# A change to a kernel

A Trainium2 kernel in raw Bass. Each change is traced through the code before it is run; then its result is given, and at the end why.

## The inputs

The reference program's inputs, by name, type and shape:

~~~text
x: float32 [8, 56, 256]
ctx_1024: float32 [8, 1500, 128]
mask_BxS2_bf1: bool [8, 1500]
L0_xattn_Wq: float32 [256, 2048]
L0_xattn_Wk: float32 [128, 2048]
L0_xattn_Wv: float32 [128, 2048]
L0_xattn_Wo: float32 [2048, 256]
L0_xattn_gq: float32 [128]
L0_xattn_gk: float32 [128]
L0_ffn_w_fc: float32 [1024, 256]
L0_ffn_w_proj: float32 [256, 1024]
L1_xattn_Wq: float32 [256, 2048]
L1_xattn_Wk: float32 [128, 1024]
L1_xattn_Wv: float32 [128, 1024]
L1_xattn_Wo: float32 [2048, 256]
L1_ffn_gate_w: float32 [8, 256]
L1_ffn_w_gate: float32 [8, 256, 176]
L1_ffn_w_up: float32 [8, 256, 176]
L1_ffn_w_down: float32 [8, 176, 256]
L1_ffn_sw_gate: float32 [256, 352]
L1_ffn_sw_up: float32 [256, 352]
L1_ffn_sw_down: float32 [352, 256]
~~~

## The kernel

This version passes the check below. Parts that the changes do not touch are left out, as marked.

~~~python
# ... lines 1 to 3 stand in the diff
ALU = mybir.AluOpType
ACT = mybir.ActivationFunctionType
AX = mybir.AxisListType
F32 = mybir.dt.float32
F16 = mybir.dt.float16
U8 = mybir.dt.uint8
B, SQ, DM = 8, 56, 256
SK, CD = 1500, 128
# ... lines 12 to 18 stand in the diff
HU = 8
QU = HU * SQ
QJ = QU // TP
NU = B * H // HU
SW = KT * QU
# ... lines 24 to 26 left out
IT = 88
# ... lines 28 to 33 stand in the diff
        return
    eng.wait_ge(sem, value)
def build(nc, x, ctx, mask, Wq0, Wk0, Wv0, Wo0, gq, gk, w_fc, w_proj,
          Wq1, Wk1, Wv1, Wo1, gate_w, w_gate, w_up, w_down, sw_gate, sw_up, sw_down, out):
    with ExitStack() as st:
        def sb(name, shape, dt=F32):
            return st.enter_context(nc.sbuf_tensor(name, shape, dt))
        def ps(name, shape, dt=F32):
# ... lines 42 to 73 stand in the diff
        mv = sb("mv", [TP, NT, 2])
        lnv = sb("lnv", [TP, NT])
        lnr = sb("lnr", [TP, NT])
# ... lines 77 to 80 left out
        wsum = sb("wsum", [128, 2])
        gam = sb("gam", [128, 2])
        thr = sb("thr", [128, 2, 2])
        amx = sb("amx", [TP, NT])
# ... lines 85 to 90 stand in the diff
            return (0, 2)[u % 2] if l == 0 else u % 3
        wq_sb = S0[:, 0:KK * H * HD].rearrange("p (k n) -> p k n", k=KK)
        qn = S0[0:TP, 4096:5120]
# ... lines 94 to 108 left out
        wfc_sb = wbuf[:, 0:2048].rearrange("p (o d) -> p o d", o=FO)
        wpj_sb = wbuf[:, 2048:4096].rearrange("p (o d) -> p o d", o=KK)
        t_fc = wbuf[:, 4096:5120].bitcast(F16).rearrange("p (o d) -> p o d", o=FO)
# ... lines 112 to 118 stand in the diff
        zT = S1[:, 3584:3584 + 896].bitcast(F16).rearrange("p (l k t) -> p l k t", l=2, k=KK)
        hbuf = qk_flat.bitcast(F32)[0:TP, 0:NT * FF] \
# ... lines 121 to 134 left out
        rsm = moe[0:TP, 8532:8536]
# ... lines 136 to 142 stand in the diff
        pk = ps("pk", [128, 2, 1024])
        praw = ps("praw", [128, 2, 512])
        pA = ps("pA", [128, 512])
        pB = ps("pB", [128, 512])
# ... lines 147 to 152 stand in the diff
        ld_ctx = [sem(f"ld_ctx{b}") for b in range(B)]
# ... lines 154 to 156 left out
        idz, consts, chain, pchain = sem("idz"), sem("consts"), sem("chain"), sem("pchain")
# ... lines 158 to 163 stand in the diff
                                                                sem("qn_ready"), sem("qT_ps"), sem("qT_ready"))
        qk_ps, qk_hi, qk_lo = sem("qk_ps"), sem("qk_hi"), sem("qk_lo")
        k_ps, k_sq, k_red, k_var, k_rstd = sem("k_ps"), sem("k_sq"), sem("k_red"), sem("k_var"), sem("k_rstd")
        k_ln, k_r0, k_newton = sem("k_ln"), sem("k_r0"), sem("k_newton")
        mask_ready, mbias_ready, ctx_masked = sem("mask_ready"), sem("mbias_ready"), sem("ctx_masked")
        class Attn:
            def __init__(self, l):
                self.raw = sem(f"raw{l}")
                self.score = sem(f"score{l}")
                self.mstep = sem(f"mstep{l}")
                self.maccT = sem(f"maccT{l}")
                self.mcol = sem(f"mcol{l}")
                self.mbc = sem(f"mbc{l}")
# ... lines 177 to 186 stand in the diff
                self.y = sem(f"y{l}")
                self.x = sem(f"x{l}")
        at = [Attn(0), Attn(1)]
        wabs, wsum_ps, gam_ready, tern, ternT_ps, ternT = (sem("wabs"), sem("wsum_ps"), sem("gam_ready"),
# ... lines 191 to 194 left out
        gwT_ps, gwT_ready, lg_ps, lg_sub, lg_exp, comb_ready = (sem("gwT_ps"), sem("gwT_ready"), sem("lg_ps"),
# ... lines 196 to 202 stand in the diff
            xv = x.rearrange("b s d -> (b s) d").rearrange("(j p) d -> p j d", p=TP)
# ... lines 204 to 235 stand in the diff
                sp.dma_start(wg_sb[:, e], w_gate[e].rearrange("(k p) i -> p k i", p=128)).then_inc(ld_moe, 16)
                sp.dma_start(wu_sb[:, e], w_up[e].rearrange("(k p) i -> p k i", p=128)).then_inc(ld_moe, 16)
# ... lines 238 to 244 stand in the diff
            wait(sp, ye_used, NT * (E + 1))
            sp.dma_start(ov, x_sb[:, :, :]).then_inc(stored, 16)
            sp.wait_ge(stored, 16)
        @block.gpsimd
        def _(pool):
            pool.memset(ident[:, :], 0.0).then_inc(idz, 1)
            pool.memset(ident16[:, :], 0.0).then_inc(idz, 1)
            pool.wait_ge(idz, 2)
            for m in (ident, ident16):
# ... lines 254 to 261 stand in the diff
            ln_pow(0)
# ... lines 263 to 298 stand in the diff
            pool.affine_select(out=tri, in_=tri, compare_op=ALU.is_gt, fill=0.0, base=0,
                               pattern=[[1, E], [-1, E]], channel_multiplier=0).then_inc(tri_ready, 1)
            ln_pow(5)
        @block.tensor
        def _(pe):
            def transpose(out_, in_, idn):
                k = in_.shape[0]
                return pe.transpose(out_, in_, idn[0:k, 0:k])
            def stream_T(n, ready, count):
                wait(pe, ready, count)
                for k in range(KK):
# ... lines 310 to 316 stand in the diff
                for i in range(4):
                    h = 4 * q + i
                    mm = transpose(bank[q % 2][:, i * 128:(i + 1) * 128], wk_sb[:, h * 128:(h + 1) * 128], ident)
                mm.then_inc(wkT_ps, 1)
            def context_T(b):
                pe.wait_ge(ld_ctx[b], 16)
                for q in range(3):
# ... lines 324 to 330 stand in the diff
                for i in range(HU):
# ... lines 332 to 369 left out
            def keys(b, g, before=None):
                u = 2 * b + g
                for t in range(KT):
                    if before:
                        before(t)
                    wait(pe, k_sq, u * KT + t - 1)
                    for n in range(2):
                        o = pk[0:KP, t % 2, n * 512:(n + 1) * 512]
                        c0 = g * 1024 + n * 512
                        for i, (lc, lw) in enumerate(((0, 0), (0, 1), (1, 0))):
                            mm = pe.matmul(o, ctxT[:, lc, b, t, :], wk16[:, lw, c0:c0 + 512],
                                           start=(i == 0), stop=(i == 2))
                    mm.then_inc(k_ps, 1)
# ... lines 383 to 392 left out
            def max_T(l, u):
                a = at[l]
                pe.wait_ge(a.mstep, (KT - 1) * (u + 1))
                for j in range(QJ):
                    mm = transpose(pA[0:TP, j * KP:(j + 1) * KP], macc[:, j * TP:(j + 1) * TP], ident)
                mm.then_inc(a.maccT, 1)
            def max_spread(l, u):
# ... lines 400 to 456 stand in the diff
            with pe.Fori(1, B - 1) as b:
                for g in range(2):
                    step0(b, g, None)
# ... lines 460 to 468 stand in the diff
                pe.wait_ge(ld_wvo[l], 32)
                for h in range(H + 1):
# ... lines 471 to 477 left out
                    if h > 0:
# ... lines 479 to 485 left out
                        if h == H:
# ... lines 487 to 494 stand in the diff
            for q in range(8):
# ... lines 496 to 553 left out
                fold(1, g)
# ... lines 555 to 587 stand in the diff
                mm = transpose(pA[:, k * E:(k + 1) * E], gw_sb[:, k * 128:(k + 1) * 128], ident)
            mm.then_inc(gwT_ps, 1)
            pe.wait_ge(at[1].x, NT)
# ... lines 591 to 622 left out
        def _(act):
# ... lines 624 to 636 left out
            def fold_hi(l, g):
                for i in range(HU):
                    n = l * H + g * HU + i
                    act.wait_ge(qk_ps, n + 1)
                    act.activation(qk[:, :, g, 0, i * SQ:(i + 1) * SQ],
                                   fold_bank(l, n).rearrange("p (b q) -> p b q", b=B),
                                   ACT.Copy).then_inc(qk_hi, 1)
            for g in range(2):
                for j in range(NT):
                    i = g * NT + j
                    act.wait_ge(q_ps, i + 1)
# ... lines 648 to 653 stand in the diff
                        if g == 1 and j == 0 and n == 0:
                            act.wait_ge(qk_ps, HU)
                        pt = pA if n == 0 else pB
                        act.activation(qT[0][:, 4 * n:4 * n + 4, j * TP:(j + 1) * TP],
                                       pt[:, 0:4 * TP].rearrange("p (h t) -> p h t", h=4),
                                       ACT.Copy).then_inc(qT_ready, 1)
                if g == 0:
                    fold_hi(0, 0)
            def square(u, t):
# ... lines 663 to 680 stand in the diff
                act.wait_ge(k_ln, u + 1)
                act.activation(krstd[:, :, :], ktmp[:, :, :], ACT.Exp, scale=-0.5).then_inc(k_r0, 1)
            act.wait_ge(wkT_ps, 4)
            act.wait_ge(wk_lo, 1)
            for t in range(KT):
                square(0, t)
            key_r0(0)
# ... lines 688 to 702 stand in the diff
                step0(0, g, g)
            with act.Fori(1, B - 1) as b:
                for g in range(2):
                    step0(b, g, None)
# ... lines 707 to 716 stand in the diff
                    act.wait_ge(a.oT_ps, h + 1)
                    act.activation(oT[l][:, h % 2, :], praw[:, h % 2, 0:TOK], ACT.Copy).then_inc(a.oT, 1)
# ... lines 719 to 738 left out
            for g in range(2):
                for i in range(HU):
# ... lines 741 to 744 left out
                    act.activation(qT[1][:, i, :], bank[m % 2][:, 0:TOK], ACT.Copy).then_inc(qT_ready, 1)
                fold_hi(1, g)
            def step1(b, g, mb, slot, n):
# ... lines 748 to 775 stand in the diff
                act.activation(xnT[:, k, :], bank[2 + k][:, 0:TOK], ACT.Copy).then_inc(xnT_ready, 1)
            act.wait_ge(lg_sub, 1)
            act.activation(ex, lg, ACT.Exp).then_inc(lg_exp, 1)
# ... lines 779 to 783 left out
        def _(dve):
# ... lines 785 to 832 left out
            for g in range(2):
                for j in range(NT):
# ... lines 835 to 841 left out
                    dve.tensor_tensor(qn.rearrange("p (h d) -> p h d", h=HU),
                                      pk[0:TP, i % 2, :].rearrange("p (h d) -> p h d", h=HU),
                                      qrstd[:, :].unsqueeze(2).broadcast_to([TP, HU, HD]),
                                      ALU.mult).then_inc(qn_ready, 1)
                if g == 0:
                    fold_lo(0, 0)
# ... lines 848 to 854 stand in the diff
                dve.tensor_reduce(ssq[:, t, :], sq[0:KP, t % 2, :].rearrange("p (h d) -> p h d", h=HU),
                                  AX.X, ALU.add).then_inc(k_red, 1)
            def key_var(u):
                dve.wait_ge(k_red, KT * (u + 1))
                dve.tensor_scalar(ssq[:, :, :], ssq[:, :, :], 1.0 / 256.0, HD * 1e-5, ALU.mult,
                                  ALU.add).then_inc(k_var, 1)
# ... lines 861 to 870 left out
            def max_col(l, u):
                a = at[l]
                dve.wait_ge(a.maccT, u + 1)
                dve.tensor_reduce(mcol[:, :], pA[0:TP, 0:QJ * KP].rearrange("p (j s) -> p j s", j=QJ), AX.X,
                                  ALU.max).then_inc(a.mcol, 1)
            def subtract(l, u, slot, c):
# ... lines 877 to 898 stand in the diff
                dve.scalar_tensor_tensor(out=t, in0=r0, scalar=-0.5, in1=r0, op0=ALU.mult,
                                         op1=ALU.mult).then_inc(k_newton, 1)
                dve.wait_ge(k_newton, 2 * u + 1)
                dve.tensor_tensor(t, t, v, ALU.mult).then_inc(k_newton, 1)
# ... lines 903 to 910 left out
            def step0(b, g, n):
                a, u = at[0], 2 * b + g
                s = tiles(slot_of(0, g)).rearrange("p t (h q) -> p t h q", h=HU)
                dve.wait_ge(k_rstd, u + 1)
# ... lines 915 to 927 stand in the diff
# ... lines 928 to 932 left out
                for t in range(m, KT):
# ... lines 934 to 942 stand in the diff
            with dve.Fori(1, B - 1) as b:
                for g in range(2):
# ... lines 945 to 952 stand in the diff
                    dve.tensor_tensor(x_sb[:, j, :], bank[j][0:TP, 0:DM], x_sb[:, j, :],
                                      ALU.add).then_inc(at[l].x, 1)
                dve.wait_ge(at[l].x, NT)
            dve.wait_ge(wsum_ps, 1)
# ... lines 957 to 1022 left out
            for q in range(2):
                dve.wait_ge(wkT_ps, 5 + q)
                dve.tensor_copy(wkT[1][:, 4 * q:4 * q + 4, :],
                                (pA if q == 0 else pB)[:, :].rearrange("p (h c) -> p h c", h=4)).then_inc(wkT_ready, 1)
            normalise(4, x_sb, xn, 1e-5, xn_ready)
            for g in range(2):
# ... lines 1029 to 1054 stand in the diff
            dve.tensor_copy(gwT, pA[:, 0:KK * E].rearrange("p (k e) -> p k e", k=KK)).then_inc(gwT_ready, 1)
# ... lines 1056 to 1058 left out
            dve.tensor_tensor(lg, pl, rmx.unsqueeze(2).broadcast_to([TP, NT, E]), ALU.subtract).then_inc(lg_sub, 1)
# ... lines 1060 to 1111 left out
~~~

## The check

Each version is built for the chip and then run in the instruction-level simulator with its race detector on. The run must end, and the outputs must be finite and agree with the reference within bounds. A version can fail by a data race, a semaphore race, a deadlock, NaN or inf, wrong values, a read of memory that it has not written, or a refusal by the build. The simulator fills memory that was never written with NaN and refuses most reads of bytes that still belong to an earlier tile.

## Change 1, to the kernel above

~~~diff
--- before.py
+++ after.py
@@ -1,3 +1,4 @@
+import math
 from contextlib import ExitStack
 import concourse.bass as bass
 from concourse import mybir
@@ -12,7 +13,6 @@
 H, HD = 16, 128
 KV1 = 8
 KP, KT = 125, 12
-CW = CD + 1
 NT, TP = 4, 112
 TOK = NT * TP
 KK = DM // 128
@@ -28,6 +28,10 @@
 NHT = E * EI // IT
 NST = 2 * EI // IT
 EXPG = 3
+NC = KT // EXPG
+CH = EXPG * QU
+NSC = 2
+SHIFT = 11 * math.log(2.0)
 NEG = -1.0e30
 def wait(eng, sem, value):
     if isinstance(value, int) and value <= 0:
@@ -42,32 +46,38 @@
             return st.enter_context(nc.psum_tensor(name, shape, dt))
         def sem(name):
             return st.enter_context(nc.semaphore(name))
-        ctx_flat = sb("ctx_sb", [128, B * KT * CW])[:, :]
-        ctx_sb = ctx_flat.rearrange("p (b t c) -> p b t c", b=B, t=KT)
+        ctx_flat = sb("ctx16", [128, B * 2 * KT * CD], F16)[:, :]
+        ctx16 = ctx_flat.rearrange("p (b l t c) -> p b l t c", b=B, l=2, t=KT)
         ctxT_flat = sb("ctxT", [128, 2 * B * KT * KP], F16)[:, :]
         ctxT = ctxT_flat.rearrange("p (l b t n) -> p l b t n", l=2, b=B, t=KT)
         S_flat = sb("S", [128, 2 * SW])[:, :]
         S = S_flat.rearrange("p (r n) -> p r n", r=2)
         qk_flat = sb("qk", [128, B * 2 * 2 * QU], F16)[:, :]
-        qk = qk_flat.rearrange("p (b g l n) -> p b g l n", b=B, g=2, l=2)
-        acT = qk_flat.bitcast(F32).rearrange("p (b g n) -> p b g n", b=B, g=2)
+        qk = qk_flat.rearrange("p (g b l n) -> p b g l n", b=B, g=2, l=2)
+        acT = qk_flat.bitcast(F32).rearrange("p (g b n) -> p b g n", b=B, g=2)
+        stage = qk_flat.bitcast(F32)[:, B * QU:B * QU + 2 * KT * CD].rearrange("p (r t c) -> p r t c", r=2, t=KT)
         wbuf = sb("wbuf", [128, 6144])
         x_sb = sb("x_sb", [TP, NT, DM])
-        xn = sb("xn", [TP, NT, DM])
+        xn_flat = sb("xn", [128, NT * DM])[:, :]
+        xn = xn_flat[0:TP].rearrange("p (j d) -> p j d", j=NT)
         xnT = sb("xnT", [128, KK, TOK])
         ident = sb("ident", [128, 128])
         ident16 = sb("ident16", [128, 128], F16)
+        ones = sb("ones", [128, 128])
+        ones16 = sb("ones16", [128, 128], F16)
         macc = sb("macc", [KP, QU])
         msp = sb("msp", [KP, QU])
         mcol = sb("mcol", [TP, QJ])
-        acn = xn[:, 0:2, :].rearrange("p j d -> p (j d)").rearrange("p (j c) -> p j c", c=CD)
-        rden = sb("rden", [TP, QJ])
-        ssq = sb("ssq", [KP, KT, HU])
-        krstd = sb("krstd", [KP, KT, HU])
-        ktmp = sb("ktmp", [KP, KT, HU])
+        dacc = xn_flat[0:KP, 0:QU]
+        rden = xn_flat[:, QU:2 * QU]
+        ssq, krstd, ktmp = [t.rearrange("p (t h) -> p t h", t=KT) for t in (
+            xnT[0:KP, :, :].rearrange("p k n -> p (k n)")[:, CH // 2:CH // 2 + KT * HU],
+            xnT[0:KP, :, :].rearrange("p k n -> p (k n)")[:, CH // 2 + KT * HU:CH // 2 + 2 * KT * HU],
+            wbuf[0:KP, SW + CH // 2:SW + CH // 2 + KT * HU])]
         mask_u8 = sb("mask_u8", [KP, B, KT], U8)
         mask_f = sb("mask_f", [KP, B, KT])
-        half_bias = sb("half_bias", [KP, B, KT])
+        half_bias = sb("half_bias", [KP, B + 3, KT])
+        shift = sb("shift", [128, 1])
         mbias = sb("mbias", [KP, 3, KT])
         mhalf = sb("mhalf", [128, 1])
         stats = sb("stats", [TP, NT, 2, 6])
@@ -85,6 +95,13 @@
         namx = sb("namx", [TP, NT])
         S0, S1 = S[:, 0, :], S[:, 1, :]
         slots = [S0, S1, wbuf[:, 0:SW]]
+        p_hi = [wbuf[0:KP, SW:SW + CH // 2].bitcast(F16).rearrange("p (t n) -> p t n", t=EXPG),
+                xnT[0:KP, :, :].rearrange("p k n -> p (k n)")[:, 0:CH // 2].bitcast(F16)
+                .rearrange("p (t n) -> p t n", t=EXPG)]
+        def chunk(slot, c):
+            return slots[slot][0:KP, c * CH:(c + 1) * CH].rearrange("p (t n) -> p t n", t=EXPG)
+        def p_lo(slot, c):
+            return slots[slot][0:KP, c * CH:c * CH + CH // 2].bitcast(F16).rearrange("p (t n) -> p t n", t=EXPG)
         def tiles(slot):
             return slots[slot][0:KP].rearrange("p (t n) -> p t n", t=KT)
         def slot_of(l, u):
@@ -112,7 +129,6 @@
         t_pj = wbuf[:, 5120:6144].bitcast(F16).rearrange("p (o d) -> p o d", o=KK)
         tneg = S0[:, 2944:3968].bitcast(F16)
         wabs_out = S0[:, 3968:4992].bitcast(F16)
-        ones = S0[:, 4992:5120]
         fcT = wbuf[:, 0:1024].bitcast(F16).rearrange("p (k n) -> p k n", k=KK)
         pjT = wbuf[:, 1024:2048].bitcast(F16).rearrange("p (o n) -> p o n", o=FO)
         hT16 = S1[:, 0:3584].bitcast(F16).rearrange("p (l o t) -> p l o t", l=2, o=FO)
@@ -136,7 +152,7 @@
         gt = moe[0:TP, 8600:8856].rearrange("p (j a b) -> p j a b", j=NT, a=E)
         eq = moe[0:TP, 8856:9112].rearrange("p (j a b) -> p j a b", j=NT, a=E)
         tri = moe[0:TP, 9112:9176].rearrange("p (a b) -> p a b", a=E)
-        wd_sb = ctx_flat[0:IT, 0:(NHT + NST) * DM] \
+        wd_sb = ctx_flat.bitcast(F32)[0:IT, 0:(NHT + NST) * DM] \
             .rearrange("p (n d) -> p n d", d=DM)
         hT = S_flat[0:IT, 0:(NHT + NST) * TOK] \
             .rearrange("p (n t) -> p n t", t=TOK)
@@ -147,6 +163,9 @@
         pA16 = pA[:, :].bitcast(F16)
         pB16 = pB[:, :].bitcast(F16)
         bank = [pk[:, 0, 0:512], pk[:, 0, 512:1024], pk[:, 1, 0:512], pk[:, 1, 512:1024]]
+        PV0, DEN0 = pB[:, 0:QU], pA[:, 0:QU]
+        def banks1(g):
+            return bank[g][:, 0:QU], bank[2 + g][:, 0:QU]
         def fold_bank(l, n):
             return (praw[:, n % 2, :] if l == 0 or n % 4 < 2 else (pA, pB)[n % 2][:, :])[:, 0:TOK]
         ld_x, ld_g, ld_wk, ld_wq, ld_mask = sem("ld_x"), sem("ld_g"), sem("ld_wk"), sem("ld_wq"), sem("ld_mask")
@@ -158,6 +177,7 @@
         ln_var, ln_rstd, xn_ready, xnT_ps, xnT_ready = (sem("ln_var"), sem("ln_rstd"), sem("xn_ready"),
                                                         sem("xnT_ps"), sem("xnT_ready"))
         ctxT_ps, ctxT_hi, ctxT_lo = sem("ctxT_ps"), sem("ctxT_hi"), sem("ctxT_lo")
+        ctx_hi, ctx_lo = sem("ctx_hi"), sem("ctx_lo")
         wk_hi, wk_lo, wkT_ps, wkT_ready, g_ready = (sem("wk_hi"), sem("wk_lo"), sem("wkT_ps"),
                                                     sem("wkT_ready"), sem("g_ready"))
         q_ps, q_sq, q_var, q_rstd, qn_ready, qT_ps, qT_ready = (sem("q_ps"), sem("q_sq"), sem("q_var"), sem("q_rstd"),
@@ -177,10 +197,11 @@
                 self.msp = sem(f"msp{l}")
                 self.sub = sem(f"sub{l}")
                 self.exp = sem(f"exp{l}")
+                self.hi = sem(f"hi{l}")
+                self.dsum = sem(f"dsum{l}")
+                self.lo = sem(f"lo{l}")
                 self.pv = sem(f"pv{l}")
                 self.rden = sem(f"rden{l}")
-                self.acn = sem(f"acn{l}")
-                self.acTps = sem(f"acTps{l}")
                 self.ac = sem(f"ac{l}")
                 self.oT_ps = sem(f"oT_ps{l}")
                 self.oT = sem(f"oT{l}")
@@ -196,7 +217,7 @@
             sem("lg_sub"), sem("lg_exp"), sem("comb_ready"))
         gu_ps, silu, moeh, ye_ps, ye_used, tri_ready = (sem("gu_ps"), sem("silu"), sem("moeh"), sem("ye_ps"),
                                                        sem("ye_used"), sem("tri_ready"))
-        ones_ready, stored = sem("ones_ready"), sem("stored")
+        stored = sem("stored")
         block = st.enter_context(nc.Block())
         @block.sync
         def _(sp):
@@ -204,32 +225,35 @@
             cv = ctx.rearrange("b (p t) c -> p b t c", t=KT)
             sp.dma_start(x_sb[:, :, :], xv).then_inc(ld_x, 16)
             sp.dma_start(wk_sb, Wk0).then_inc(ld_wk, 16)
-            sp.dma_start(ctx_sb[0:KP, 0, :, 0:CD], cv[:, 0]).then_inc(ld_ctx[0], 16)
+            sp.dma_start(stage[0:KP, 0], cv[:, 0]).then_inc(ld_ctx[0], 16)
             sp.dma_start(wq_sb, Wq0.rearrange("(k p) n -> p k n", p=128)).then_inc(ld_wq, 16)
             sp.dma_start(g2[:, 0:1], gq.rearrange("(d a) -> d a", a=1)).then_inc(ld_g, 16)
             sp.dma_start(g2[:, 1:2], gk.rearrange("(d a) -> d a", a=1)).then_inc(ld_g, 16)
-            for b in range(1, B):
-                sp.dma_start(ctx_sb[0:KP, b, :, 0:CD], cv[:, b]).then_inc(ld_ctx[b], 16)
+            sp.dma_start(stage[0:KP, 1], cv[:, 1]).then_inc(ld_ctx[1], 16)
             sp.dma_start(mask_u8[:, :, :], mask.rearrange("b (p t) -> p b t", t=KT)).then_inc(ld_mask, 16)
+            for b in range(2, B):
+                wait(sp, ctxT_ps, 3 * (b - 1))
+                wait(sp, ctx_lo, b - 1)
+                sp.dma_start(stage[0:KP, b % 2], cv[:, b]).then_inc(ld_ctx[b], 16)
             wait(sp, k_ps, NU * KT)
             wait(sp, k_red, NU * KT)
             sp.dma_start(wv_sb, Wv0.rearrange("c (h d) -> c h d", h=H)).then_inc(ld_wvo[0], 16)
             wo0_v = Wo0.rearrange("(h d) n -> d h n", h=H)
             sp.dma_start(wo_lo, wo0_v[:, 0:HU, :]).then_inc(ld_wvo[0], 16)
-            wait(sp, at[0].pv, 2 * (NU - 1))
+            wait(sp, at[0].pv, NC * (NU - 1))
             sp.dma_start(wo_hi[0], wo0_v[:, HU:H, :]).then_inc(ld_wo_hi[0], 16)
-            wait(sp, at[0].pv, 2 * NU)
+            wait(sp, at[0].pv, NC * NU)
             sp.dma_start(wfc_sb, w_fc.rearrange("(o p) d -> p o d", p=128)).then_inc(ld_ffn, 16)
             sp.dma_start(wpj_sb, w_proj.rearrange("(o p) d -> p o d", p=128)).then_inc(ld_ffn, 16)
             wait(sp, at[0].y, 1)
             wait(sp, tern, 2)
             sp.dma_start(wk1_sb, Wk1).then_inc(ld_wk1, 16)
             sp.dma_start(wq_sb, Wq1.rearrange("(k p) n -> p k n", p=128)).then_inc(ld_wq1, 16)
-            wait(sp, at[1].pv, 2 * (NU - 2))
+            wait(sp, at[1].pv, NC * (NU - 2))
             sp.dma_start(wv_sb[:, 0:KV1, :], Wv1.rearrange("c (h d) -> c h d", h=KV1)).then_inc(ld_wvo[1], 16)
             wo1_v = Wo1.rearrange("(h d) n -> d h n", h=H)
             sp.dma_start(wo_lo, wo1_v[:, 0:HU, :]).then_inc(ld_wvo[1], 16)
-            wait(sp, at[1].pv, 2 * (NU - 1))
+            wait(sp, at[1].pv, NC * (NU - 1))
             sp.dma_start(wo_hi[1], wo1_v[:, HU:H, :]).then_inc(ld_wo_hi[1], 16)
             wait(sp, at[1].raw, NU * KT)
             for e in range(E):
@@ -238,7 +262,7 @@
             sp.dma_start(sg_sb, sw_gate.rearrange("(k p) i -> p k i", p=128)).then_inc(ld_moe, 16)
             sp.dma_start(su_sb, sw_up.rearrange("(k p) i -> p k i", p=128)).then_inc(ld_moe, 16)
             sp.dma_start(gw_sb, gate_w).then_inc(ld_moe, 16)
-            wait(sp, at[1].pv, 2 * NU)
+            wait(sp, at[1].pv, NC * NU)
             sp.dma_start(wd_sb[:, 0:NHT, :], w_down.rearrange("e (a p) d -> p (e a) d", p=IT)).then_inc(ld_wd, 16)
             sp.dma_start(wd_sb[:, NHT:NHT + NST, :], sw_down.rearrange("(a p) d -> p a d", p=IT)).then_inc(ld_wd, 16)
             ov = out.rearrange("b s d -> (b s) d").rearrange("(j p) d -> p j d", p=TP)
@@ -254,8 +278,11 @@
                 pool.affine_select(out=m[:, :], in_=m[:, :], compare_op=ALU.not_equal, fill=1.0, base=0,
                                    pattern=[[-1, 128]], channel_multiplier=1).then_inc(consts, 1)
             pool.memset(mhalf[:, :], -0.5).then_inc(consts, 1)
-            pool.memset(ctx_sb[0:KP, :, :, CD:CW], 1.0).then_inc(consts, 1)
-            pool.wait_ge(consts, 4)
+            pool.memset(ones[:, :], 1.0).then_inc(consts, 1)
+            pool.memset(ones16[:, :], 1.0).then_inc(consts, 1)
+            pool.memset(shift[:, :], SHIFT).then_inc(consts, 1)
+            pool.memset(half_bias[:, B:B + 3, :], 0.0).then_inc(consts, 1)
+            pool.wait_ge(consts, 7)
             def ln_pow(n):
                 pool.wait_ge(ln_var, n + 1)
                 pool.tensor_tensor(lnr[:, :], lnv[:, :], mhalf[0:TP, :].broadcast_to([TP, NT]), ALU.pow).then_inc(ln_rstd, 1)
@@ -263,36 +290,79 @@
             for i in range(2 * NT):
                 pool.wait_ge(q_var, i + 1)
                 pool.tensor_tensor(qrstd[:, :], qvar[:, :], mhalf[0:TP, :].broadcast_to([TP, HU]), ALU.pow).then_inc(q_rstd, 1)
-            def subtract0(u, slot):
-                a = at[0]
-                pool.wait_ge(a.msp, u + 1)
-                for c in range(KT // EXPG):
-                    s = tiles(slot)[:, c * EXPG:(c + 1) * EXPG, :]
-                    pool.tensor_tensor(s, s, msp[:, :].unsqueeze(1).broadcast_to([KP, EXPG, QU]),
-                                       ALU.subtract).then_inc(a.sub, 1)
-            def batch1(b, mb, first):
-                if not first:
-                    pool.wait_ge(at[1].score, 2 * KT * (b - 2) + 1)
+                pool.wait_ge(ctx_hi, i + 1)
+                pool.tensor_tensor(ctx16[0:KP, i, 1], stage[0:KP, i % 2], ctx16[0:KP, i, 0],
+                                   ALU.subtract).then_inc(ctx_lo, 1)
+            def subtract0(u, slot, c):
+                pool.tensor_tensor(chunk(slot, c), chunk(slot, c),
+                                   msp[:, :].unsqueeze(1).broadcast_to([KP, EXPG, QU]),
+                                   ALU.subtract).then_inc(at[0].sub, 1)
+            def sum_weights(l, u, slot, c, first):
+                a, s = at[l], chunk(slot, c)
+                pool.wait_ge(a.exp, NC * u + c + 1)
+                steps = (NSC * EXPG - 1) * u
+                for t in range(EXPG):
+                    i = c * EXPG + t
+                    if i == 0:
+                        continue
+                    if i == 1:
+                        if not first:
+                            pool.wait_ge(a.pv, NC * u - (0 if l == 0 else NC - 1 - NSC))
+                    else:
+                        pool.wait_ge(a.dsum, steps + i - 1)
+                    pool.tensor_tensor(dacc, s[:, 0, :] if i == 1 else dacc, s[:, t, :], ALU.add).then_inc(a.dsum, 1)
+            def low_halves(l, u, slot, c):
+                a = at[l]
+                pool.wait_ge(a.hi, NC * u + c + 1)
+                if c < NSC:
+                    pool.wait_ge(a.dsum, (NSC * EXPG - 1) * u + c * EXPG + EXPG - 1)
+                pool.tensor_tensor(p_lo(slot, c), chunk(slot, c), p_hi[c % 2], ALU.subtract).then_inc(a.lo, 1)
+            def unit0(u, slot, first):
+                pool.wait_ge(at[0].msp, u + 1)
+                subtract0(u, slot, 0)
+                for c in range(NC):
+                    if c + 1 < NC:
+                        subtract0(u, slot, c + 1)
+                    if c < NSC:
+                        sum_weights(0, u, slot, c, first)
+                    low_halves(0, u, slot, c)
+            for g in range(2):
+                unit0(g, slot_of(0, g), g == 0)
+            with pool.Fori(1, B) as b:
+                for g in range(2):
+                    unit0(2 * b + g, slot_of(0, g), False)
+            pool.wait_ge(at[0].pv, NC * NU)
+            pool.wait_ge(mask_ready, 2)
+            def mask_context(b):
+                for l in range(2):
+                    pool.tensor_tensor(ctx16[0:KP, b, l], ctx16[0:KP, b, l],
+                                       mask_f[:, b, :].unsqueeze(2).broadcast_to([KP, KT, CD]),
+                                       ALU.mult).then_inc(ctx_masked, 1)
+            with pool.Fori(0, 5) as b:
+                mask_context(b)
+            for n in range(1, 5):
+                ln_pow(n)
+            with pool.Fori(5, B) as b:
+                mask_context(b)
+            def mask_bias(b, mb):
                 pool.tensor_tensor(mbias[:, mb, :], half_bias[:, b, :], half_bias[:, b, :],
                                    ALU.add).then_inc(mbias_ready, 1)
-                pool.tensor_tensor(ctx_sb[0:KP, b, :, :], ctx_sb[0:KP, b, :, :],
-                                   mask_f[:, b, :].unsqueeze(2).broadcast_to([KP, KT, CW]),
-                                   ALU.mult).then_inc(ctx_masked, 1)
-            for g in range(2):
-                subtract0(g, slot_of(0, g))
-            with pool.Fori(1, B) as b:
-                for g in range(2):
-                    subtract0(2 * b + g, slot_of(0, g))
-            wait(pool, at[0].pv, 2 * (NU - 1))
-            pool.memset(ones, 1.0).then_inc(ones_ready, 1)
-            for n in range(1, 5):
-                ln_pow(n)
-            pool.wait_ge(mask_ready, 2)
-            for b in range(2):
-                batch1(b, b, True)
+            def unit1(b, g, mb, slot, first=False):
+                u = 2 * b + g
+                for c in range(NC):
+                    if c < NSC:
+                        sum_weights(1, u, slot, c, first)
+                    low_halves(1, u, slot, c)
+                if g == 1:
+                    pool.wait_ge(at[1].score, KT * (u + 1))
+                    mask_bias(b + 3, mb)
+            for b in range(3):
+                mask_bias(b, b)
+            for u in range(4):
+                unit1(u // 2, u % 2, u // 2, slot_of(1, u), u == 0)
             with pool.Fori(0, 2) as i:
-                for k in range(3):
-                    batch1(3 * i + 2 + k, (2 + k) % 3, False)
+                for k in range(6):
+                    unit1(3 * i + 2 + k // 2, k % 2, (2 + k // 2) % 3, slot_of(1, 4 + k))
             pool.wait_ge(at[1].raw, NU * KT)
             pool.memset(tri, 1.0).then_inc(pchain, 1)
             pool.wait_ge(pchain, 1)
@@ -310,7 +380,7 @@
                     for j in range(NT):
                         mm = transpose(bank[2 + k][:, j * TP:(j + 1) * TP], xn[:, j, k * 128:(k + 1) * 128], ident)
                     mm.then_inc(xnT_ps, 1)
-            pe.wait_ge(consts, 4)
+            pe.wait_ge(consts, 7)
             pe.wait_ge(ld_wk, 16)
             for q in range(4):
                 wait(pe, wkT_ready, q - 1)
@@ -324,7 +394,7 @@
                     n = 3 * b + q
                     wait(pe, ctxT_lo, n - 1)
                     for i in range(4):
-                        mm = transpose(praw[:, n % 2, i * KP:(i + 1) * KP], ctx_sb[0:KP, b, 4 * q + i, 0:CD], ident)
+                        mm = transpose(praw[:, n % 2, i * KP:(i + 1) * KP], stage[0:KP, b % 2, 4 * q + i, :], ident)
                     mm.then_inc(ctxT_ps, 1)
             stream_T(0, xn_ready, NT)
             def fold(l, g):
@@ -400,57 +470,68 @@
                 a = at[l]
                 pe.wait_ge(a.mcol, u + 1)
                 for j in range(QJ):
-                    mm = pe.transpose(pA[0:KP, j * TP:(j + 1) * TP], mcol[:, j:j + 1].broadcast_to([TP, KP]),
+                    mm = pe.transpose((pA, pB)[l][0:KP, j * TP:(j + 1) * TP], mcol[:, j:j + 1].broadcast_to([TP, KP]),
                                       ident[0:TP, 0:TP])
                 mm.then_inc(a.mbc, 1)
-            def attend(l, b, g, slot, outs, between=None):
+            def weights(l, slot, c, den, stop):
+                for t in range(EXPG):
+                    pe.matmul(den, ones16[0:KP, :], p_hi[c % 2][:, t, :], start=False, stop=False)
+                    mm = pe.matmul(den, ones16[0:KP, :], p_lo(slot, c)[:, t, :], start=False,
+                                   stop=stop and t == EXPG - 1)
+                return mm
+            def attend(l, b, g, slot, c, pv, den, last=False):
                 a, u = at[l], 2 * b + g
-                s = tiles(slot)
-                for c in range(2):
-                    if l == 0 and c == 0:
-                        wait(pe, a.msp, u + 1)
-                    if l == 0 and c == 1:
-                        wait(pe, a.ac, u)
-                    if l == 1:
-                        wait(pe, a.acn, 2 * u + c - 1)
-                    for j in range(2):
-                        for t in range(KT):
-                            if c == 0 and j == 0 and t % EXPG == 0:
-                                pe.wait_ge(a.exp, u * (KT // EXPG) + t // EXPG + 1)
-                            q = 2 * c + j
-                            mm = pe.matmul(outs[c][0:TP, j * CW:(j + 1) * CW], s[:, t, q * TP:(q + 1) * TP],
-                                           ctx_sb[0:KP, b, t, :], start=(t == 0), stop=(t == KT - 1))
-                    mm.then_inc(a.pv, 1)
-                    if c == 0 and between:
-                        between()
-            def attended_T(l, u):
-                a = at[l]
-                pe.wait_ge(a.acn, 2 * u + 2)
-                wait(pe, a.ac, u)
-                for j in range(QJ):
-                    mm = transpose(pB[:, j * TP:(j + 1) * TP], acn[:, j, :], ident)
-                mm.then_inc(a.acTps, 1)
+                if c == 0:
+                    wait(pe, a.ac, u - l)
+                pe.wait_ge(a.hi, NC * u + c + 1)
+                for t in range(EXPG):
+                    for lc in range(2):
+                        pe.matmul(pv, ctx16[0:KP, b, lc, EXPG * c + t, :], p_hi[c % 2][:, t, :],
+                                  start=(c == 0 and t == 0 and lc == 0), stop=False)
+                pe.wait_ge(a.lo, NC * u + c + 1)
+                for t in range(EXPG):
+                    mm = pe.matmul(pv, ctx16[0:KP, b, 0, EXPG * c + t, :], p_lo(slot, c)[:, t, :],
+                                   start=False, stop=(c == NC - 1 and t == EXPG - 1))
+                if c == (NC - 1 if l == 0 else NSC):
+                    if l == 0:
+                        wait(pe, a.msp, (NU if last else u + 2))
+                    pe.wait_ge(a.dsum, (NSC * EXPG - 1) * (u + 1))
+                    pe.matmul(den, ones[0:KP, :], dacc, start=True, stop=False)
+                if l == 1 and c >= NSC:
+                    mm = weights(l, slot, c, den, c == NC - 1)
+                if l == 0 and c == NC - 1:
+                    for d in range(NSC, NC):
+                        mm = weights(l, slot, d, den, d == NC - 1)
+                mm.then_inc(a.pv, 1)
             pe.wait_ge(wk_lo, 1)
             pe.wait_ge(qn_ready, 2 * NT)
             keys(0, 0)
             pe.wait_ge(qT_ready, 4 * NT)
             fold(0, 1)
             pe.wait_ge(qk_lo, H)
+            pe.wait_ge(ctx_lo, B)
             def step0(b, g, n):
                 u = 2 * b + g
+                bp, gp = (b, 0) if g == 1 else (b - 1, 1)
                 def in_scores(t):
                     if t == 3 and n != 0:
                         max_spread(0, u - 1)
-                    if t == 8 and n not in (0, 1):
-                        attended_T(0, u - 2)
+                    if t == 7 and n not in (0, 1):
+                        attend(0, b - 1, g, slot_of(0, g), NC - 1, PV0, DEN0)
+                def in_keys(t):
+                    if t in (4, 9) and n != 0:
+                        attend(0, bp, gp, slot_of(0, gp), t // 5, PV0, DEN0)
                 scores(0, b, g, in_scores)
                 if n != -1:
                     bn, gn = (b, 1) if g == 0 else (b + 1, 0)
-                    keys(bn, gn)
+                    keys(bn, gn, in_keys)
+                else:
+                    in_keys(4)
+                    in_keys(9)
                 if n != 0:
-                    bp, gp = (b, 0) if g == 1 else (b - 1, 1)
-                    attend(0, bp, gp, slot_of(0, gp), (pA, pB))
-                    pe.wait_ge(at[0].acn, 2 * u - 1)
+                    attend(0, bp, gp, slot_of(0, gp), 2, PV0, DEN0)
+                    if n != 1:
+                        pe.wait_ge(at[0].rden, u - 1)
                 max_T(0, u)
             for g in range(2):
                 step0(0, g, g)
@@ -460,9 +541,11 @@
             step0(B - 1, 0, None)
             step0(B - 1, 1, -1)
             max_spread(0, NU - 1)
-            attended_T(0, NU - 2)
-            attend(0, B - 1, 1, slot_of(0, 1), (pA, pB))
-            attended_T(0, NU - 1)
+            attend(0, B - 1, 0, slot_of(0, 0), NC - 1, PV0, DEN0)
+            for c in range(NC):
+                if c == NC - 1:
+                    pe.wait_ge(at[0].rden, NU - 1)
+                attend(0, B - 1, 1, slot_of(0, 1), c, PV0, DEN0, last=True)
             def project(l):
                 a = at[l]
                 pe.wait_ge(a.ac, NU)
@@ -487,8 +570,7 @@
                             mm.then_inc(a.y, 1)
                     if l == 0 and h == HU:
                         pe.wait_ge(wabs, 2)
-                        pe.wait_ge(ones_ready, 1)
-                        pe.matmul(pA[:, 0:2], ones, wsum[:, :], start=True, stop=True).then_inc(wsum_ps, 1)
+                        pe.matmul(pA[:, 0:2], ones[:, :], wsum[:, :], start=True, stop=True).then_inc(wsum_ps, 1)
             project(0)
             pe.wait_ge(gam_ready, 1)
             pe.wait_ge(tern, 2)
@@ -555,33 +637,32 @@
             pe.wait_ge(qk_lo, 2 * H)
             def step1(b, g, slot, n):
                 u = 2 * b + g
+                ba = b - 1 if n < 9 else pe.snap(b - 1, min_val=0, max_val=B - 1)
                 def in_scores(t):
-                    if t == 3 and n >= 1:
+                    if t == 2 and n >= 1:
+                        max_T(1, u - 1)
+                    if t == 5 and n >= 1:
+                        if n >= 2:
+                            pe.wait_ge(at[1].sub, NC * (u - 1))
                         max_spread(1, u - 1)
-                    if t == 8 and n >= 3:
-                        attended_T(1, u - 3)
+                    if t > 0 and t % EXPG == 0 and n >= 2:
+                        attend(1, ba, g, (slot + 1) % 3, t // EXPG - 1, *banks1(g))
                 scores(1, b, g, in_scores)
-                def between():
-                    if n >= 1:
-                        pe.wait_ge(at[1].sub, 4 * u)
-                    max_T(1, u)
                 if n >= 2:
-                    pe.wait_ge(ctx_masked, b)
-                    attend(1, b - 1, g, (slot + 1) % 3, (bank[0], bank[1]), between)
-                else:
-                    between()
+                    attend(1, ba, g, (slot + 1) % 3, NC - 1, *banks1(g))
             for u in range(4):
                 step1(u // 2, u % 2, slot_of(1, u), u)
             with pe.Fori(0, 2) as i:
                 for k in range(6):
                     step1(3 * i + 2 + k // 2, k % 2, slot_of(1, 4 + k), 9)
-            max_spread(1, NU - 1)
-            attended_T(1, NU - 3)
-            pe.wait_ge(ctx_masked, B)
-            attend(1, B - 1, 0, slot_of(1, NU - 2), (bank[0], bank[1]))
-            attended_T(1, NU - 2)
-            attend(1, B - 1, 1, slot_of(1, NU - 1), (bank[0], bank[1]))
-            attended_T(1, NU - 1)
+            max_T(1, NU - 1)
+            for c in range(NC):
+                attend(1, B - 1, 0, slot_of(1, NU - 2), c, *banks1(0))
+                if c == 0:
+                    pe.wait_ge(at[1].sub, NC * (NU - 1))
+                    max_spread(1, NU - 1)
+            for c in range(NC):
+                attend(1, B - 1, 1, slot_of(1, NU - 1), c, *banks1(1))
             project(1)
             pe.wait_ge(ld_moe, 16 * (2 * E + 3))
             for k in range(KK):
@@ -648,6 +729,7 @@
                     wait(act, q_var, i)
                     act.activation(qsq, pk[0:TP, i % 2, :], ACT.Square).then_inc(q_sq, 1)
                     context_hi(i)
+                    act.activation(ctx16[0:KP, i, 0], stage[0:KP, i % 2], ACT.Copy).then_inc(ctx_hi, 1)
                     for n in range(2):
                         m = 2 * i + n
                         act.wait_ge(qT_ps, m + 1)
@@ -663,18 +745,17 @@
                 act.wait_ge(k_ps, u * KT + t + 1)
                 wait(act, k_red, u * KT + t - 1)
                 act.activation(sq[0:KP, t % 2, :], pk[0:KP, t % 2, :], ACT.Square).then_inc(k_sq, 1)
-            def exps(l, u, slot, c):
+            def exps(l, u, slot, c, first=False):
                 a = at[l]
-                act.wait_ge(a.sub, u * (KT // EXPG) + c + 1)
-                s = slots[slot][0:KP, c * EXPG * QU:(c + 1) * EXPG * QU]
-                act.activation(s, s, ACT.Exp).then_inc(a.exp, 1)
+                act.wait_ge(a.sub, u * NC + c + 1)
+                act.activation(chunk(slot, c), chunk(slot, c), ACT.Exp, bias=shift[0:KP, :]).then_inc(a.exp, 1)
+                if not first or c > 1:
+                    act.wait_ge(a.pv, NC * u + (max(0, c - 1) if l == 0 else c - 1))
+                act.wait_ge(a.exp, u * NC + c + 1)
+                act.activation(p_hi[c % 2], chunk(slot, c), ACT.Copy).then_inc(a.hi, 1)
             def copy_max(u):
                 act.wait_ge(at[0].mbc, u + 1)
                 act.activation(msp[:, :], pA[0:KP, 0:QU], ACT.Copy).then_inc(at[0].msp, 1)
-            def store_ac(l, b, g):
-                a, u = at[l], 2 * b + g
-                act.wait_ge(a.acTps, u + 1)
-                act.activation(acT[:, b, g, :], pB[:, 0:QU], ACT.Copy).then_inc(a.ac, 1)
             def key_r0(u):
                 act.wait_ge(k_var, u + 1)
                 act.activation(ktmp[:, :, :], ssq[:, :, :], ACT.Ln).then_inc(k_ln, 1)
@@ -688,15 +769,17 @@
             fold_hi(0, 1)
             def step0(b, g, n):
                 u = 2 * b + g
+                def exps0(c):
+                    if n != 0:
+                        exps(0, u - 1, slot_of(0, 1 - g), c, n == 1)
                 if n != 0:
                     copy_max(u - 1)
-                if n not in (0, 1):
-                    store_ac(0, b - 1, g)
+                exps0(0)
                 for t in range(KT):
                     if n != -1:
                         square(u + 1, t)
-                    if n != 0 and t % 3 == 2:
-                        exps(0, u - 1, slot_of(0, 1 - g), t // 3)
+                    if t in (1, 6, 10):
+                        exps0((1, 6, 10).index(t) + 1)
                 if n != -1:
                     key_r0(u + 1)
             for g in range(2):
@@ -707,10 +790,8 @@
             step0(B - 1, 0, None)
             step0(B - 1, 1, -1)
             copy_max(NU - 1)
-            store_ac(0, B - 1, 0)
-            for c in range(KT // EXPG):
+            for c in range(NC):
                 exps(0, NU - 1, slot_of(0, 1), c)
-            store_ac(0, B - 1, 1)
             def project(l):
                 a = at[l]
                 for h in range(H):
@@ -748,28 +829,27 @@
                 a, u = at[1], 2 * b + g
                 if g == 0:
                     act.wait_ge(mbias_ready, b + 1)
-                if n >= 3:
-                    act.wait_ge(a.pv, 2 * (u - 2))
                 for t in range(KT):
+                    if n >= 3 and t % EXPG == 0:
+                        act.wait_ge(a.pv, NC * (u - 3) + t // EXPG + 1)
                     act.wait_ge(a.raw, u * KT + t + 1)
                     act.activation(tiles(slot)[:, t, :], praw[0:KP, t % 2, 0:QU], ACT.Identity,
                                    bias=mbias[:, mb, t:t + 1], scale=float(HD) ** -0.5).then_inc(a.score, 1)
-                if n >= 3:
-                    bp, gp = (b - 1, 0) if g == 1 else (b - 2, 1)
-                    store_ac(1, bp, gp)
-                if n >= 1:
-                    for c in range(KT // EXPG):
-                        exps(1, u - 1, (slot + 2) % 3, c)
+                    if t % EXPG == EXPG - 1:
+                        c = t // EXPG
+                        if c < NC - 1 and n >= 2:
+                            exps(1, u - 2, (slot + 1) % 3, c + 1, n == 2)
+                        if c == NC - 1 and n >= 1:
+                            exps(1, u - 1, (slot + 2) % 3, 0, n == 1)
             for u in range(4):
                 step1(u // 2, u % 2, u // 2, slot_of(1, u), u)
             with act.Fori(0, 2) as i:
                 for k in range(6):
                     step1(3 * i + 2 + k // 2, k % 2, (2 + k // 2) % 3, slot_of(1, 4 + k), 9)
-            store_ac(1, B - 2, 1)
-            for c in range(KT // EXPG):
+            for c in range(1, NC):
+                exps(1, NU - 2, slot_of(1, NU - 2), c)
+            for c in range(NC):
                 exps(1, NU - 1, slot_of(1, NU - 1), c)
-            store_ac(1, B - 1, 0)
-            store_ac(1, B - 1, 1)
             project(1)
             for k in range(KK):
                 act.wait_ge(xnT_ps, 3 * KK + k + 1)
@@ -848,7 +928,7 @@
             dve.wait_ge(ld_mask, 16)
             dve.tensor_copy(mask_f[:, :, :], mask_u8[:, :, :]).then_inc(mask_ready, 1)
             dve.wait_ge(mask_ready, 1)
-            dve.tensor_scalar(half_bias[:, :, :], mask_f[:, :, :], -NEG / 2, NEG / 2, ALU.mult,
+            dve.tensor_scalar(half_bias[:, 0:B, :], mask_f[:, :, :], -NEG / 2, NEG / 2, ALU.mult,
                               ALU.add).then_inc(mask_ready, 1)
             def key_sum(u, t):
                 dve.wait_ge(k_sq, u * KT + t + 1)
@@ -877,22 +957,15 @@
                 a = at[l]
                 if c == 0:
                     dve.wait_ge(a.mbc, u + 1)
-                s = tiles(slot)[:, c * EXPG:(c + 1) * EXPG, :]
-                dve.tensor_tensor(s, s, pA[0:KP, 0:QU].unsqueeze(1).broadcast_to([KP, EXPG, QU]),
+                s = chunk(slot, c)
+                dve.tensor_tensor(s, s, pB[0:KP, 0:QU].unsqueeze(1).broadcast_to([KP, EXPG, QU]),
                                   ALU.subtract).then_inc(a.sub, 1)
-            def finish(l, u, outs, c):
-                a = at[l]
-                dve.wait_ge(a.pv, 2 * u + c + 1)
-                v = outs[c][0:TP, 0:2 * CW].rearrange("p (j c) -> p j c", j=2)
-                if c == 0:
-                    wait(dve, a.acTps, u)
-                r = rden[:, 2 * c:2 * c + 2]
-                dve.tensor_scalar(r, v[:, :, CD], 1e-30, None, ALU.max).then_inc(a.rden, 1)
-                dve.wait_ge(a.rden, 4 * u + 2 * c + 1)
-                dve.reciprocal(r, r).then_inc(a.rden, 1)
-                dve.wait_ge(a.rden, 4 * u + 2 * c + 2)
-                dve.tensor_tensor(acn[:, 2 * c:2 * c + 2, :], v[:, :, 0:CD],
-                                  r.unsqueeze(2).broadcast_to([TP, 2, CD]), ALU.mult).then_inc(a.acn, 1)
+            def finish(l, b, g, pv, den):
+                a, u = at[l], 2 * b + g
+                dve.wait_ge(a.pv, NC * (u + 1))
+                dve.reciprocal(rden, den).then_inc(a.rden, 1)
+                dve.wait_ge(a.rden, u + 1)
+                dve.tensor_tensor(acT[:, b, g, :], pv, rden, ALU.mult).then_inc(a.ac, 1)
             def key_newton(u):
                 r0, t, v = krstd[:, :, :], ktmp[:, :, :], ssq[:, :, :]
                 dve.wait_ge(k_r0, u + 1)
@@ -915,13 +988,15 @@
                 if n == 0:
                     dve.wait_ge(qT_ps, 4 * NT)
                     dve.wait_ge(qk_ps, H)
-                if n not in (0, 1):
-                    dve.wait_ge(a.pv, 2 * (u - 1))
                 for t in range(KT):
+                    if n not in (0, 1) and t % EXPG == 0 and t // EXPG < NC - 1:
+                        dve.wait_ge(a.pv, NC * (u - 2) + (t // EXPG + 1 if t // EXPG < NSC else NC))
                     dve.wait_ge(a.raw, u * KT + t + 1)
                     dve.tensor_tensor(s[:, t, :, :], praw[0:KP, t % 2, 0:QU].rearrange("p (h q) -> p h q", h=HU),
                                       krstd[:, t, :].unsqueeze(2).broadcast_to([KP, HU, SQ]),
                                       ALU.mult).then_inc(a.score, 1)
+                if n not in (0, 1):
+                    finish(0, b - 1, g, PV0, DEN0)
                 m = 1
                 if n != -1:
                     for t in range(KT):
@@ -934,9 +1009,6 @@
                     max_step(0, u, slot_of(0, g), t)
                 if n != -1:
                     key_newton(u + 1)
-                if n != 0:
-                    finish(0, u - 1, (pA, pB), 0)
-                    finish(0, u - 1, (pA, pB), 1)
                 max_col(0, u)
             for g in range(2):
                 step0(0, g, g)
@@ -945,8 +1017,8 @@
                     step0(b, g, None)
             step0(B - 1, 0, None)
             step0(B - 1, 1, -1)
-            for c in range(2):
-                finish(0, NU - 1, (pA, pB), c)
+            for g in range(2):
+                finish(0, B - 1, g, PV0, DEN0)
             def residual(l):
                 dve.wait_ge(at[l].y, 1)
                 for j in range(NT):
@@ -1029,26 +1101,29 @@
                 fold_lo(1, g)
             def step1(b, g, slot, n):
                 u = 2 * b + g
-                subs = list(range(KT // EXPG)) if n >= 1 else []
+                if n >= 2:
+                    subtract(1, u - 2, (slot + 1) % 3, NC - 1)
+                if n >= 1:
+                    max_col(1, u - 1)
                 for t in range(1, KT):
                     max_step(1, u, slot, t)
-                    if t >= 4 and t % 2 == 0 and subs:
-                        subtract(1, u - 1, (slot + 2) % 3, subs.pop(0))
-                if n >= 2:
-                    finish(1, u - 2, (bank[0], bank[1]), 0)
-                max_col(1, u)
-                if n >= 2:
-                    finish(1, u - 2, (bank[0], bank[1]), 1)
+                    if t == 2 and n >= 3:
+                        bf, gf = (b - 1, 0) if g == 1 else (b - 2, 1)
+                        finish(1, bf, gf, *banks1(gf))
+                    if t in (4, 7, 10) and n >= 1:
+                        subtract(1, u - 1, (slot + 2) % 3, t // EXPG - 1)
             for u in range(4):
                 step1(u // 2, u % 2, slot_of(1, u), u)
             with dve.Fori(0, 2) as i:
                 for k in range(6):
                     step1(3 * i + 2 + k // 2, k % 2, slot_of(1, 4 + k), 9)
-            for c in range(KT // EXPG):
+            subtract(1, NU - 2, slot_of(1, NU - 2), NC - 1)
+            max_col(1, NU - 1)
+            finish(1, B - 2, 1, *banks1(1))
+            for c in range(NC):
                 subtract(1, NU - 1, slot_of(1, NU - 1), c)
-            for u in (NU - 2, NU - 1):
-                for c in range(2):
-                    finish(1, u, (bank[0], bank[1]), c)
+            for g in range(2):
+                finish(1, B - 1, g, *banks1(g))
             residual(1)
             normalise(5, x_sb, xn, 1e-5, xn_ready)
             dve.wait_ge(gwT_ps, 1)
~~~

### Trace

1. Hunks in order.
- Constants: `CW` goes; `NC=4`, `CH=3*448=1344`, `NSC=2`, `SHIFT` arrive.
- Buffers: `ctx_sb` becomes fp16 `ctx16`. `qk` and `acT` go g-major. `stage` is laid over `qk_flat`. `xn` becomes `xn_flat`, with `dacc` and `rden` in it. `ones`, `ones16`, `shift` are new. `ssq`, `krstd` move into `xnT`, `ktmp` into `wbuf`. `half_bias` grows. `p_hi`, `chunk`, `p_lo` are views. `wd_sb` is recast.
- PSUM names: `PV0`=pB, `DEN0`=pA, `banks1`.
- Semaphores: `ctx_hi`, `ctx_lo`, `hi`, `dsum`, `lo` in; `acn`, `acTps`, `ones_ready` out.
- SP: context loads are double-buffered; `pv` counts become `NC` per unit.
- Pool: more constants, `ctx_lo` subtraction, weight sums, low halves, mask work.
- PE: new `attend`, `weights`, `step0`, `step1`.
- ACT: `ctx_hi` copy, split `exps`, `store_ac` removed.
- DVE: new `finish`, `subtract`, waits.

2. Space. `ctx_sb` took 8*12*129*4 = 49536 bytes per partition, `ctx16` takes 8*2*12*128*2 = 49152. New: 512+256+144+4 = 916. Removed: 3*384 = 1152 and 16. The net is -636, so space closes.

3. View bounds. `stage` starts at fp32 element 8*448 = 3584 and is 3072 long, ending at 6656 of 7168. In `xnT` (896 fp32), `p_hi[1]` has 0..671, `ssq` 672..767, `krstd` 768..863. `ktmp` is `wbuf` 6048..6143 of 6144. All are inside.

4. Do early key statistics overwrite a live `xnT`? `pe.wait_ge(qn_ready, 2 * NT)` stands before `keys(0, 0)`, so the q projections that read `xnT` are finished, and `ssq` is written only after `k_sq`, which follows `k_ps`. That closes it.

5. Refill of `stage`. For b=2, SP waits `ctxT_ps` 3 and `ctx_lo` 1. PE has made all twelve transposes of batch 0, and Pool has subtracted batch 0 after `ctx_hi` 1, so ACT's copy is also finished. For b=7 the waits are 18 and 6: batch 5, the last user of slot 1, is finished. The loads close.

6. Who reuses the `stage` bytes after the last batch? In fp16 elements `stage` spans 7168..13311. `qk` in the new order "(g b l n)" puts g=1 at 7168..14335. Slot 1 is fp16 10240..13311, which meets b=3 to b=6 of g=1. `fold_hi(0, 1)` writes `qk[:, :, 1, 0, i*56:(i+1)*56]` over all b on all 128 partitions. At b=4, l=0 the region starts at 7168+4*896 = 10752, inside slot 1. The overlap is real.

7. Last readers of slot 1 (batch 7). PE transposes are followed by `ctxT_hi`/`ctxT_lo` work. ACT's own `ctx_hi` copy is covered through `qT_ready` 16, which ACT raises after it and PE waits for ahead of `fold(0, 1)`. Pool runs `pool.wait_ge(ctx_hi, i + 1)` with i=7, then reads `stage[0:KP, 1]` and increments `ctx_lo` to 8. Does anything make ACT's `fold_hi(0, 1)` come after that Pool read?

8. Waits on ACT's path. After i=7: `act.wait_ge(wkT_ps, 4)`, `act.wait_ge(wk_lo, 1)`, twelve `square(0,t)` with `k_ps` and `k_red`, `key_r0(0)` with `k_var` and `k_ln`, then `fold_hi(0, 1)` with `act.wait_ge(qk_ps, n + 1)`, n=8..15. PE raises `qk_ps` in `fold(0, 1)`, preceded by `wk_lo`, `qn_ready` 8, `keys(0, 0)` and `qT_ready` 16. The line `pe.wait_ge(ctx_lo, B)` stands after `fold(0, 1)` and after `pe.wait_ge(qk_lo, H)`. It therefore orders only later PE work.

9. Could another chain carry Pool's eighth subtraction? Pool's preceding increment is `q_rstd` 8, issued before that subtraction; it covers batches up to 6 only. The next increments after it are `ctx_lo` 8 and, in `unit0(0, ...)`, `sub`, which needs `msp` 1 and thus scores from the finished `qk`. `ctx_lo` is a new name, so no unchanged left-out line can wait on it; its waits are SP's (at most 6) and PE's late one. No chain reaches ACT. DVE's `fold_lo(0, 1)`, whose body is left out, writes the l=1 half and has no `ctx_lo` wait either. The Trainium skill's overview says engines have independent instruction streams synchronized only through semaphores, so the Pool read and the ACT write are unordered. By time, Pool's 1536-element two-input subtraction probably ends earlier, during the twelve squares, but time is not an order.

10. Constants. `shift` is first read in `exps`, after `sub` from Pool, which wrote it. PE waits `consts` 7; the increments are 2+1+1+1+1+1 = 7. `half_bias` 0..7 is DVE's, 8..10 Pool's. These close.

11. Layer 0 liveness, middle unit. In step u, PE runs chunk 3 of u-2 at t=7, needing `msp` u; `max_spread(0, u-1)` at t=3 provides it. ACT's chunk 2 exponent at t=6 waits for `pv` 4(u-1)+1, given before keys t=4; its chunk 3 at t=10 waits for +2, given before keys t=9. DVE's score at t=6 waits for all four of u-2, and PE reaches its t=7 callback with raw 6 out, needing only scores from before 6. No cycle appears.

12. Layer 0 banks. DEN0 shares pA with the maximum broadcast. The first DEN0 write waits for `msp` u+2, so ACT has read pA; `max_T` waits `rden` u-1, so DVE has read DEN0. PV0's next start waits `ac`. All closed.

13. Operands. Each instruction of `finish` reads one PSUM tensor, and the multiply also reads SBUF `rden`. Pool's new operands all lie in SBUF. Weights are at most 2^11, safe in fp16. Layer 1's `attend` waits for `hi`, `lo` and `ac` before reuse; no certain earlier fault shows.

14. Weighing. The unordered pair in steps 6 to 9 exists on every schedule and comes before the first scores. Nothing in layer 0 blocks first, and values would likely be right. The forecast is a data race between Pool's last read of `stage` and the writes of `qk` group 1.

Verdict before the run: it fails with a data race (chance of passing: 8 in 100).

### Result

The version failed with a data race.

~~~text
RaceCondition: Single-core race (core 0)
WRITE(qk) without proper synchronization with prior op READ(qk) which is Pool instruction #31, but this WRITE is only synchronized with Pool instructions through #30.
Prior Instruction I-172 :  PL TensorTensor wait:S[ctx_hi]>=8 out=[dt.float16@ctx16_set+23040:[[24576, 125], [1, 1536]]] in=[dt.float32@qk_set+5120:[[7168, 125], [1, 1536]], dt.float16@ctx16_set+21504:[[24576, 125], [1, 1536]]] op=AluOpType.subtract  update:S[ctx_lo]++1
Current Instruction I-6414 : ACT Activation wait:S[qk_ps]>=9 out=[dt.float16@qk_set+7168:[[14336, 128], [896, 8], [1, 56]]] in=[dt.float32@praw_set:[[1024, 128], [1, 448]], 0, 1, 0] func=ActivationFunctionType.Copy  update:S[qk_hi]++1
~~~

## Trying a fix

Steps 6 to 9 found this fault. The unordered read is Pool instruction #31, I-172, raising ctx_lo to 8 from stage slot 1; the write is ACT's I-6414, behind qk_ps>=9. A repair must put ctx_lo 8 before that ninth qk_ps increment. Moving PE's late wait ahead of fold(0, 1) does so.

~~~diff
--- before.py
+++ after.py
@@ -508,7 +508,7 @@
             keys(0, 0)
             pe.wait_ge(qT_ready, 4 * NT)
+            pe.wait_ge(ctx_lo, B)
             fold(0, 1)
             pe.wait_ge(qk_lo, H)
-            pe.wait_ge(ctx_lo, B)
             def step0(b, g, n):
                 u = 2 * b + g
~~~

Every group 1 fold now follows Pool's eighth subtraction, so ACT is ordered through qk_ps; DVE's left-out fold_lo likely is too, through qk_ps or qk_hi. No deadlock follows: qT_ready 16 already lies after ACT's eighth ctx_hi, and Pool's subtraction needs nothing from fold(0, 1). Buffers and counts stay as they were. The main risk is a later fault that this early stop hid, since attention in both layers was rewritten and has not yet run. Chance of passing: 77 in 100.

The patched version failed with a data race.

~~~text
RaceCondition: Single-core race (core 0)
WRITE(xn) without proper synchronization with prior op READ(xn) which is DVE instruction #1172, but this WRITE is only synchronized with DVE instructions through #1171.
Prior Instruction I-9827 : DVE TensorTensor wait:S[rden1]>=14 out=[dt.float32@qk_set+6272:[[7168, 128], [1, 448]]] in=[dt.float32@pk_set+512:[[2048, 128], [1, 448]], dt.float32@xn_set+448:[[1024, 128], [1, 448]]] op=AluOpType.mult  update:S[ac1]++1
Current Instruction I-9834 : DVE Reciprocal wait:S[pv1]>=60 out=[dt.float32@xn_set+448:[[1024, 128], [1, 448]]] in=[dt.float32@pk_set+1024:[[2048, 128], [1, 448]]]  update:S[rden1]++1
~~~

### A second try, on top of the first

The first fault is gone; its patch held and another fault now shows. I-9827, DVE #1172, is finish(1, B - 2, 1) for unit 13: its multiply reads rden. I-9834 is the reciprocal of finish(1, B - 1, 0), unit 14, which overwrites rden after pv1>=60. Its own rden1>=14 wait covers only #1171. Unit 14's last subtraction precedes finish 13, and its attend waits only for ac1 13, so pv1 60 never follows that multiply. In the steady loop, maccT depends on later mstep work and carries the order; layer 0's last unit has ac0 15. The change's shared rden and unrolled tail set this off. Unit 15 has the same gap: PE awaits only ac1 14. The repair tried here supplies ac1 14 and 15 before these two reciprocals.

~~~diff
--- before.py
+++ after.py
@@ -1124,4 +1124,5 @@
                 subtract(1, NU - 1, slot_of(1, NU - 1), c)
             for g in range(2):
+                dve.wait_ge(at[1].ac, NU - 2 + g)
                 finish(1, B - 1, g, *banks1(g))
             residual(1)
~~~

With NU 16 the new waits are 14 and 15, exactly the multiplies already issued, so each reciprocal follows the previous read of rden and neither wait can block. The later projection waits for ac1 16 before its output reaches the residual, which also covers the final rden read before xn is rewritten. The simulator got through most of layer 1 before stopping; remaining risk lies in the unseen tail and in the numeric bounds. Chance of passing: 84 in 100.

The patched version passed the check.

The run confirms both orders together, not on a chip. The patch cures; `fold(0, 1)` can no longer overlap Pool's last subtraction. `fold_lo` was a guess at left-out lines. "A repair must put ctx_lo 8 before that ninth qk_ps increment" is too strict: a wait for `ctx_lo` 8 on ACT itself, ahead of `fold_hi(0, 1)`, would order that write as well, though it would leave DVE's `fold_lo(0, 1)` to be looked at apart. "So pv1 60 never follows that multiply" is false: nothing orders them. "The change's shared rden" is wrong too: `rden` was shared before. "Its own rden1>=14 wait" is I-9827's, not I-9834's.

## Why change 1 failed

Engines are ordered only through semaphores, and unsynchronized access to the same memory is a real hazard, as the Trainium skill's overview says. Before the change the context had its own buffer, `ctx_sb`, so no write of `qk` could reach it. A chip could be harmed by the first race: if ACT wrote first, the low half of batch 7's context would be wrong. This was not run on a chip.

The second rule is the check's for two DVE instructions: a write needs a wait or an explicit drain that covers the completion of the earlier read, and issue order alone does not count. Whether a chip could be harmed by this second pair, both on DVE, the runs do not show. Before the change, `finish` ran `wait(dve, a.acTps, u)` ahead of its first write of `rden`. That count followed the previous unit's `acn`, and with it the last read of `rden`. The change removed the wait. In layer 0 PE's `ac` wait in `attend`, and in layer 1's loop the `maccT` wait, still give the order; in layer 1's tail nothing does for the reciprocals of units 14 and 15.

The trace in hindsight. The forecast was right, by the right pair. Steps 6 to 9 decided it, with `q_rstd` 8 as the last Pool increment carried. The second fault was not foreseen: step 13 took layer 1's `ac` wait as enough for reuse, but in `attend` it is `u - l`, one unit short for `rden` in the tail.

Step 11 has a false phrase: "ACT's chunk 2 exponent at t=6 waits for `pv`". In `exps` the `ACT.Exp` is issued before that wait; only the `ACT.Copy` into `p_hi` stands behind it. The same holds for what the step says of chunk 3 at t=10. The values 4(u-1)+1 and +2 are right. Step 11 also rests on the left-out body of `scores` for where the callback and the score wait stand, and step 9 on the left-out `fold_lo`. The patched version settles that no deadlock follows there in the simulator.

To carry over. When a staging buffer is laid over a buffer written later, list every engine that reads the last staged item and find, for every overlapping writer, a wait, an explicit drain or a chain of these that covers each final read; a wait on another engine covers a writer only if the writer waits, directly or through other engines, for something that this engine does after that wait. When a wait is removed, check what else it ordered, and check an unrolled tail apart from the loop.
